# A change to a kernel

A Trainium2 kernel in raw Bass. Each change is traced through the code before it is run; then its result is given, and at the end why.

## The inputs

From the reference program:

~~~python
kernel_name = 'mk_xattn_ffn_d2_seqx_r4_0f9454'
~~~

The reference program's inputs, by name, type and shape:

~~~text
x: float32 [1, 2048, 256]
ctx_1024: float32 [1, 1601, 256]
L0_xattn_Wq: float32 [256, 128]
L0_xattn_Wk: float32 [256, 128]
L0_xattn_Wv: float32 [256, 128]
L0_xattn_Wo: float32 [128, 256]
L0_xattn_bo: float32 [256]
L0_xattn_Wfc: float32 [256, 256]
L0_xattn_ln_gamma: float32 [256]
L0_xattn_ln_beta: float32 [256]
L0_ffn_router_w: float32 [8, 256]
L0_ffn_expert_bias: float32 [8]
L0_ffn_w1: float32 [8, 512, 256]
L0_ffn_w3: float32 [8, 512, 256]
L0_ffn_w2: float32 [8, 256, 512]
L0_ffn_sw1: float32 [2, 512, 256]
L0_ffn_sw3: float32 [2, 512, 256]
L0_ffn_sw2: float32 [2, 256, 512]
L1_xattn_Wq_c: float32 [256, 256]
L1_xattn_bq_c: float32 [256]
L1_xattn_Wk_s: float32 [256, 256]
L1_xattn_bk_s: float32 [256]
L1_xattn_Wv_s: float32 [256, 256]
L1_xattn_bv_s: float32 [256]
L1_xattn_Wq_s: float32 [256, 256]
L1_xattn_bq_s: float32 [256]
L1_xattn_Wk_c: float32 [256, 256]
L1_xattn_bk_c: float32 [256]
L1_xattn_Wv_c: float32 [256, 256]
L1_xattn_bv_c: float32 [256]
L1_xattn_Wg: float32 [256, 512]
L1_xattn_bg: float32 [256]
L1_ffn_gate_W: float32 [8, 256]
L1_ffn_expert_W: float32 [8, 256, 256]
L1_ffn_out_W: float32 [256, 256]
~~~

## The kernel

This version passes the check below. Parts that the changes do not touch are left out, as marked.

~~~python
import concourse.bass as bass
from concourse import mybir
from contextlib import ExitStack
F32 = mybir.dt.float32
F32R = mybir.dt.float32r
I32 = mybir.dt.int32
ALU = mybir.AluOpType
ACT = mybir.ActivationFunctionType
AX = mybir.AxisListType.X
ds = bass.ds
P = 128
D = 256
DC = D // P
S = 2048
NT = S // P
C = 1601
NC = -(-C // P)
CP = NC * P
HA = 128
E = 8
NSH = 2
F = 512
EPS = 1e-5
BIG = 3.0e38
RT = 256
NR = (2 * S + E * (RT - 1)) // RT
def pairs(eng, n, body):
    main = (n - 2) // 2 * 2
    if main > 0:
        with eng.Fori(0, main // 2) as j:
            body(j * 2, 0, True)
            body(j * 2 + 1, 1, True)
    for i in range(main, n):
        body(i, i % 2, i + 2 < n)
def fours(eng, n, body):
    with eng.Fori(0, n // 4 - 1) as j:
        for q in range(4):
            body(j * 4 + q, q, True)
    for q in range(4):
        body(n - 4 + q, q, False)
def pairs3(eng, n, body):
    main = (n - 3) // 2 * 2
    with eng.Fori(0, main // 2) as j:
        body(j * 2, 0, 4)
        body(j * 2 + 1, 1, 4)
    for i in range(main, n):
        body(i, i % 2, n - i)
def turns(eng, n, body):
    for i in range(2, n):
        body(i, i % 2, i < n - 1)
def mm3(pe, out, wh, wl, xh, xl, first, last):
    pe.matmul(out, wh, xh, start=first, stop=False)
    pe.matmul(out, wh, xl, start=False, stop=False)
    return pe.matmul(out, wl, xh, start=False, stop=last)
def build(nc, A, out):
    top = ExitStack()
    with top:
        def sb(ctx, name, shape, dt=F32):
            return ctx.enter_context(nc.sbuf_tensor(name, shape, dt))
        def split_pair(ctx, name, shape):
            return sb(ctx, name + "_hi", shape, F32R), sb(ctx, name + "_lo", shape, F32R)
        banks = [top.enter_context(nc.psum_tensor(f"bank{i}", [P, 512], F32)) for i in range(0, 4)]
        wide = top.enter_context(nc.psum_tensor("wide", [P, 4 * 512], F32))
        X = sb(top, "X", [P, NT * D])
        ident = sb(top, "ident", [P, P])
        MV = sb(top, "MV", [P, 2 * NT])
        RSTD = sb(top, "RSTD", [P, NT])
        SHIFT = sb(top, "SHIFT", [P, NT])
        mhalf = sb(top, "mhalf", [P, NT])
        stats = sb(top, "stats", [P, 6 * NT])
        rows = sb(top, "rows", [P, 9 * D])
        GAMMA, BETA, BFC, BV_S, BV_C, BG = (rows[:, j * D:(j + 1) * D] for j in range(6))
        BIASE = rows[:, 6 * D:6 * D + E]
        cols = sb(top, "cols", [P, 16])
# ... lines 75 to 81 stand in the diff
                for s in got:
                    nc.gpsimd.sem_clear(s)
                free_sems.extend(got)
            ctx.callback(give_back)
            return got
        waiting_loads = []
        def start_loads(sp):
            for dst, dram, sem in waiting_loads:
                sp.dma_start(dst, dram.rearrange("(c p) n -> p c n", p=P)).then_inc(sem, 16)
            waiting_loads.clear()
        def blk_loads(blk, then=None):
            if waiting_loads or then:
                @blk.sync
                def _(sp):
                    start_loads(sp)
                    if then:
                        then(sp)
        def row_statistics(dve, src, st):
            def partial(g):
                for i in range(4 * g, 4 * g + 4):
                    dve.bn_stats(out=stats[:, 6 * i:6 * i + 6], in_=src[:, D * i:D * i + D]).then_inc(st, 1)
            partial(0)
            for g in range(NT // 4):
                if g + 1 < NT // 4:
                    partial(g + 1)
                dve.wait_ge(st, 8 * g + 4)
                for i in range(4 * g, 4 * g + 4):
                    dve.bn_aggr(out=MV[:, 2 * i:2 * i + 2], in_=stats[:, 6 * i:6 * i + 6]).then_inc(st, 1)
        def inverse_deviations(pool, st, ve, rs):
            for g in range(NT // 4):
                four = RSTD[:, 4 * g:4 * g + 4]
                pool.wait_ge(st, min(8 * g + 12, 2 * NT))
                pool.tensor_scalar(four, MV[:, 8 * g + 1:8 * g + 8:2], EPS, None, ALU.add).then_inc(ve, 1)
                pool.wait_ge(ve, g + 1)
                pool.tensor_tensor(four, four, mhalf[:, 0:4], ALU.pow).then_inc(rs, 1)
        def shifts(dve):
            return dve.scalar_tensor_tensor(out=SHIFT[:, :], in0=MV[:, 0::2], scalar=-1.0, in1=RSTD[:, :], op0=ALU.mult,
                                            op1=ALU.mult)
        def request(ctx, tag, spec, until_split=None):
            total = sum(kc * n for kc, n in spec.values())
            if until_split is None:
                raw = sb(ctx, tag + "raw", [P, total])
            hi, lo = split_pair(ctx, tag, [P, total])
            if until_split is not None:
                raw = sb(until_split, tag + "raw", [P, total])
            loaded = sems(ctx, " ".join(f"{tag}ld{j}" for j in range(len(spec))))
            at, off = {}, 0
            for (name, (kc, n)), sem in zip(spec.items(), loaded):
                r, h, l = (t[:, off:off + kc * n].rearrange("p (c n) -> p c n", c=kc) for t in (raw, hi, lo))
                waiting_loads.append((r, A[name], sem))
                at[name] = (h, l, r, sem)
                off += kc * n
            return at
        def split_now(tag, *groups):
            with ExitStack() as ctx:
                hi_done, lo_done = sems(ctx, f"{tag}hi {tag}lo")
                blk = ctx.enter_context(nc.Block())
                items = [m for g in groups for m in g.values()]
                blk_loads(blk)
                @blk.scalar
                def _(act):
                    for j, (hi, lo, raw, loaded) in enumerate(items):
                        act.wait_ge(loaded, 16)
                        act.activation(hi, raw, ACT.Copy).then_inc(hi_done, 1)
                @blk.vector
                def _(dve):
                    for j, (hi, lo, raw, loaded) in enumerate(items):
                        dve.wait_ge(hi_done, j + 1)
                        dve.tensor_tensor(lo, raw, hi.bitcast(F32), ALU.subtract).then_inc(lo_done, 1)
        def transpose_pass(tag, n, kc, source, products, evac, on_pool=None):
            with ExitStack() as ctx:
                t_in = sb(ctx, tag + "tin", [P, 2, kc, P])
                s_hi, s_lo = split_pair(ctx, tag + "slot", [P, 2, kc, P])
                fi, td, hd, ld, md, de = sems(ctx, " ".join(tag + s for s in "fi td hd ld md de".split()))
                blk = ctx.enter_context(nc.Block())
                blk_loads(blk)
                if on_pool:
                    blk.gpsimd(on_pool)
                @blk.vector
                def _(dve):
# ... lines 162 to 208 left out
        def request_shared(ctx, tag, e, raw):
            loaded = sems(ctx, f"{tag}ld1 {tag}ld3 {tag}ld2")
# ... lines 211 to 214 left out
        def shared_expert(tag, raw, loads, XT_hi, XT_lo, on_pool=None, after=None):
            NB, FC, TB = S // 512, F // P, 4
            W = DC * F * 2 + FC * D
            with ExitStack() as ctx:
# ... lines 219 to 222 left out
                (whi, wlo, hd, sd, gd, ghi, glo, yd, yf) = sems(
# ... lines 224 to 326 left out
        def routed_experts(table, rows_in, rows_out):
# ... lines 328 to 331 left out
            with ExitStack() as ctx:
# ... lines 333 to 340 left out
                (l0, l1, l2, xl0, xl1, td, xhi, xlo, whi, w0, w1, w2, hd, sd, gd, ghi, glo, yd, ye, ysf) = sems(
# ... lines 342 to 376 left out
                def _(pool):
                    pool.sem_inc(ysf, 2)
                    def store(j, par, half, first):
                        pool.wait_ge(ye, j + 1 + 1)
                        pool.wait_ge(yd, 1)
                        pool.dma_start(rows_out[ds(j * RT, RT), :].rearrange("(t p) d -> p t d", p=P),
                                       ys[:, par, :].rearrange("p (t d) -> p t d", d=D)).then_inc(stored_results, 16)
                        pool.wait_ge(stored_results, 16 * (j + 1))
# ... lines 385 to 517 left out
        def ingest(tag, XT_hi, XT_lo, keep=None, statistics=True):
            with ExitStack() as ctx:
                xn = keep if keep is not None else sb(ctx, tag + "xn", [P, 4 * D])
                t_in = sb(ctx, tag + "tin", [P, 4 * D]) if keep is not None else xn
                st, ve, rs, ns, xe, xo, td, hd, ld, kd = sems(
# ... lines 523 to 585 left out
        def static_pass(tag, n, src_hi, src_lo, products, act_evac, dve_evac, by_pairs=None, on_sync=None):
            with ExitStack() as ctx:
                md, ae, de, pmd, pae, pde = sems(ctx, " ".join(tag + x for x in "md ae de pmd pae pde".split()))
# ... lines 589 to 623 left out
        def attention(tag, nq, Q_hi, Q_lo, Wq_hi, Wq_lo, bq, kc, scale, nk, nk_cols, K_hi, K_lo, V_hi, V_lo, vw,
# ... lines 625 to 628 left out
            with ExitStack() as ctx:
# ... lines 630 to 638 left out
                (s_done, t_done, pv_done, q_done, thi, tlo, qhi, qlo, mx, exp_done, o_free, f_act, chain, inv_done) = sems(
# ... lines 640 to 840 left out
        def first_attention(Q_hi, Q_lo, scale, K_hi, K_lo, V_hi, V_lo, wof, router, Fx, XT_hi, XT_lo, LG, on_sync):
# ... lines 842 to 846 left out
            with ExitStack() as ctx:
# ... lines 848 to 858 left out
                (s_done, t_done, pv_done, thi, tlo, mx, exp_done, f_act, chain, inv_done) = sems(
                    ctx, " ".join("a0" + s for s in "s t pv thi tlo mx ex fa ch iv".split()))
                (with_beta, summed, cx_high, cx_split, joined, added, stat1, inv1, normal1, scaled, residual, stat2, inv2,
                 normal2, turned, high_done, low_done, logits_done, kept) = sems(
# ... lines 863 to 1109 left out
        def row_logits(tag, W, XT_hi, XT_lo, LG, bias):
            wh, wl, raw, loaded = W
            NB = S // 512
            with ExitStack() as ctx:
                by_expert = sb(ctx, tag + "by_expert", [E, S])
                wd, lgd, cpd, tpd = sems(ctx, " ".join(tag + s for s in "wd lgd cpd tpd".split()))
# ... lines 1116 to 1147 left out
        def moe_phase(ph, w12, pos, table, XT_hi, XT_lo, XN, LG, raw, loaded):
            rows_out = nc.dram_tensor("routed_results", (NR * RT, D), F32, kind="Internal").ap()
            with ExitStack() as ctx:
# ... lines 1151 to 1163 left out
                ones = sb(ctx, "ones", [P, P])
                ones_r = sb(ctx, "ones_r", [P, P], F32R)
                below = sb(ctx, "below", [P, P], F32R)
                rk, ch, xp, pm = sems(ctx, "rk rch rxp rpm")
                blk = ctx.enter_context(nc.Block())
                def wide3(t, n=NT):
                    return t.unsqueeze(2).to_broadcast([P, n, E])
                @blk.gpsimd
                def _(pool):
                    pool.iota(ranki[:, :, :], pattern=[[0, NT], [-1, E]], base=E, channel_multiplier=0).then_inc(rk, 1)
                    pool.iota(limi[:, :, :], pattern=[[0, E], [RT, E]], base=0, channel_multiplier=0).then_inc(rk, 1)
                    pool.iota(tli[:, :, :], pattern=[[1, NR + 1], [0, E]], base=0, channel_multiplier=0).then_inc(rk, 1)
                    pool.memset(ones[:, :], 1.0).then_inc(rk, 1)
                    pool.wait_ge(rk, 4)
                    pool.affine_select(out=below[:, :], in_=ones[:, :], compare_op=ALU.is_gt, fill=0.0, base=0,
                                       pattern=[[1, P]], channel_multiplier=-1).then_inc(rk, 1)
                @blk.scalar
                def _(act):
                    act.wait_ge(rk, 4)
                    act.activation(ones_r[:, :], ones[:, :], ACT.Copy).then_inc(pm, 1)
                    act.wait_ge(xp, 1)
                    act.activation(ex[:, :], dd[:, :], ACT.Exp).then_inc(xp, 1)
                @blk.tensor
                def _(pe):
                    pe.wait_ge(rk, 5)
                    pe.wait_ge(pm, 2)
                    m = chosen[:, :, :].rearrange("p i e -> p (i e)")
                    pe.matmul(banks[0][:, 0:NT * E], below[:, :], m, start=True, stop=True)
                    pe.matmul(banks[1][:, 0:NT * E], ones_r[:, :], m, start=True, stop=True).then_inc(pm, 1)
                @blk.vector
                def _(dve):
                    count = [0]
                    def link(ins):
                        count[0] += 1
                        ins.then_inc(ch, 1)
                        dve.wait_ge(ch, count[0])
                    def first_of_largest(logits, m, oh):
                        link(dve.reduce_max(m[:, :], logits, AX))
                        link(dve.tensor_tensor(t3[:, :, :], logits, wide3(m[:, :]), ALU.is_equal))
                        link(dve.tensor_tensor(t3[:, :, :], t3[:, :, :], rank[:, :, :], ALU.mult))
                        link(dve.reduce_max(tm[:, :], t3[:, :, :], AX))
                        link(dve.tensor_tensor(oh[:, :, :], rank[:, :, :], wide3(tm[:, :]), ALU.is_equal))
                    dve.wait_ge(rk, 5)
                    link(dve.tensor_copy(rank[:, :, :], ranki[:, :, :]))
                    link(dve.tensor_copy(lim[:, :, :], limi[:, :, :]))
                    link(dve.tensor_copy(tl[:, :, :], tli[:, :, :]))
                    first_of_largest(LG[:, :, :], m1, oh1)
                    link(dve.scalar_tensor_tensor(out=LG2[:, :, :], in0=oh1[:, :, :], scalar=-BIG, in1=LG[:, :, :],
                                                  op0=ALU.mult, op1=ALU.add))
                    first_of_largest(LG2[:, :, :], m2, oh2)
                    dve.tensor_tensor(dd[:, :], m2[:, :], m1[:, :], ALU.subtract).then_inc(xp, 1)
                    dve.wait_ge(pm, 1)
                    dve.tensor_tensor(chosen[:, :, :], oh1[:, :, :], oh2[:, :, :], ALU.add).then_inc(pm, 1)
                    dve.wait_ge(xp, 2)
                    link(dve.tensor_scalar(tm[:, :], ex[:, :], 1.0, None, ALU.add))
                    link(dve.reciprocal(w12[:, 0, :], tm[:, :]))
                    link(dve.tensor_tensor(w12[:, 1, :], ex[:, :], w12[:, 0, :], ALU.mult))
                    dve.wait_ge(pm, 3)
                    link(dve.memset(before[:, 0, :], 0.0))
                    for i in range(1, NT):
                        link(dve.tensor_tensor(before[:, i, :], before[:, i - 1, :], banks[1][:, (i - 1) * E:i * E],
                                               ALU.add))
                    link(dve.tensor_tensor(count_e[:, :], before[:, NT - 1, :], banks[1][:, (NT - 1) * E:NT * E], ALU.add))
                    link(dve.tensor_tensor(cmp8[:, :, :], wide3(count_e[:, :], E), lim[:, :, :], ALU.is_gt))
                    link(dve.reduce_sum(tiles_e[:, :], cmp8[:, :, :], AX))
                    link(dve.memset(first_e[:, 0:1], 0.0))
                    for e in range(1, E):
                        link(dve.tensor_tensor(first_e[:, e:e + 1], first_e[:, e - 1:e], tiles_e[:, e - 1:e], ALU.add))
                    link(dve.tensor_tensor(end_e[:, :], first_e[:, :], tiles_e[:, :], ALU.add))
                    link(dve.tensor_tensor(before[:, :, :], before[:, :, :],
                                           banks[0][:, 0:NT * E].rearrange("p (i e) -> p i e", e=E), ALU.add))
                    link(dve.scalar_tensor_tensor(out=slot[:, :, :], in0=first_e[:, :].unsqueeze(1).to_broadcast([P, NT, E]),
                                                  scalar=float(RT), in1=before[:, :, :], op0=ALU.mult, op1=ALU.add))
                    for k, oh in enumerate((oh1, oh2)):
                        link(dve.tensor_tensor(t3[:, :, :], oh[:, :, :], slot[:, :, :], ALU.mult))
                        link(dve.reduce_sum(tm[:, :], t3[:, :, :], AX))
                        link(dve.tensor_copy(pos[:, k, :], tm[:, :]))
                    link(dve.tensor_tensor(tl[:, :, :], end_e[:, :].unsqueeze(1).to_broadcast([P, NR + 1, E]),
                                           tl[:, :, :], ALU.is_le))
                    link(dve.reduce_sum(te[:, :], tl[:, :, :], AX))
# ... lines 1244 to 1255 stand in the diff
            with ExitStack() as s_ex:
                back = sb(s_ex, "back", [P, 2, NT, D])
# ... lines 1258 to 1267 stand in the diff
                                               ALU.mult).then_inc(weighed, 1)
                def combine(dve, done, n):
                    dve.wait_ge(done, n)
                    for k in range(2):
                        dve.wait_ge(weighed, (k + 1) * NT)
                        for i in range(0, NT, 4):
                            x = X[:, i * D:(i + 4) * D].rearrange("p (i d) -> p i d", d=D)
                            m = dve.tensor_tensor(x, x, back[:, k, i:i + 4, :], ALU.add)
                        if k == 0:
                            m.then_inc(done, 1)
                            dve.wait_ge(done, n + 1)
                shared_expert("s1", raw, loaded, XT_hi, XT_lo, on_pool=gather, after=combine)
        def first_row(i):
            return max(0, (2 * C * P * i + C - S) // (2 * S))
        def last_row(i):
            return min(C - 1, (2 * C * (P * i + P - 1) + C - S) // (2 * S) + 1)
        def tail(ctx, Ks, Vs, C2S, tent, touching, tent_at, raw, loaded):
            AW = D + E
            def views(k, v):
                return (k[:, 0, 0:1024].rearrange("p (c n) -> p c n", c=2 * DC),
                        k[:, 0, 1024:2048].rearrange("p (c n) -> p c n", c=2 * DC),
                        k[:, 1, 0:512].rearrange("p (c n) -> p c n", c=DC),
                        k[:, 1, 512:512 + DC * AW].rearrange("p (c n) -> p c n", c=DC),
                        k[:, 1, 1152:1152 + DC * D].rearrange("p (c n) -> p c n", c=DC),
                        v[:, 0:4, :].rearrange("p a (c n) -> p (a c) n", n=P).rearrange("p (r c) n -> p r c n", r=2),
                        v[:, 4:6, :].rearrange("p r (c n) -> p r c n", n=P))
            g_hi, e_hi, o_hi, ea_hi, eb_hi, gin_hi, xt_hi = views(Ks[0], Vs[0])
            g_lo, e_lo, o_lo, ea_lo, eb_lo, gin_lo, xt_lo = views(Ks[1], Vs[1])
            rawg, rawe, rawo, rawl = (raw[n] for n in ("L1_xattn_WgT", "expert01", "L1_ffn_out_WT", "L1_ffn_gate_WT"))
            ldg, lde, ldo, ldl = (loaded[n] for n in ("L1_xattn_WgT", "expert01", "L1_ffn_out_WT", "L1_ffn_gate_WT"))
            inter = sb(ctx, "inter", [P, 2, D])
            dif = sb(ctx, "dif", [P, 2, D])
            gl = sb(ctx, "gl", [P, 2, D])
            xn = sb(ctx, "xn3", [P, 2, D])
            mx, sm, cn, sc = (sb(ctx, n, [P, 2, 2]) for n in ("mx3", "sm3", "cn3", "sc3"))
            ex, pr, over = (sb(ctx, n, [P, 2, E]) for n in ("ex3", "pr3", "over3"))
            (w_high, w_low, ew_done, ew_high, ew_low) = sems(ctx, "w_high w_low ew_done ew_high ew_low")
            (between, copied, mixed, turned, in_high, in_low, gated, biased, squashed, moved, stat, inv, normal, x_turned,
             x_high, x_low, produced, soft, exped, added, out_done, stored) = sems(
                ctx, "between copied mixed turned in_high in_low gated biased squashed moved stat inv normal x_turned "
                     "x_high x_low produced soft exped added out_done stored")
            bI, bT, bG, bX = banks
            bA, bB = (wide[:, 0:512], wide[:, 1024:1536]), (wide[:, 512:1024], wide[:, 1536:2048])
            blk = ctx.enter_context(nc.Block())
            def tile(i):
                return slice(i * D, (i + 1) * D)
            def two(t):
                return t.rearrange("p (c n) -> p c n", c=DC)
            @blk.sync
            def _(sp):
                for i in range(NT):
                    sp.wait_ge(out_done, i + 1)
                    sp.dma_start(out[0, i * P:(i + 1) * P, :], X[:, tile(i)]).then_inc(stored, 16)
                sp.wait_ge(stored, 16 * NT)
            @blk.tensor
            def _(pe):
                def interpolate(i):
                    if i:
                        pe.wait_ge(copied, i)
                    for r in touching[i]:
                        t = tent[:, tent_at[i, r]:tent_at[i, r] + P]
                        x = slice(r * P, (r + 1) * P)
                        pe.matmul(two(bI[:, 0:D]), t, CT_hi[:, :, x], start=r == touching[i][0], stop=False)
                        m = pe.matmul(two(bI[:, 0:D]), t, CT_lo[:, :, x], start=False, stop=r == touching[i][-1])
                    m.then_inc(between, 1)
                def turn(i):
                    if i:
                        pe.wait_ge(in_low, i)
                    for c in range(DC):
                        pe.transpose(bT[:, c * P:(c + 1) * P], C2S[:, i * D + c * P:i * D + (c + 1) * P], ident[:, :])
                    pe.wait_ge(copied, i + 1)
                    for c in range(DC):
                        m = pe.transpose(bT[:, D + c * P:D + (c + 1) * P], inter[:, i % 2, c * P:(c + 1) * P], ident[:, :])
                    m.then_inc(turned, 1)
                def gate(i):
                    if i == 0:
                        pe.wait_ge(w_low, 1)
                    else:
                        pe.wait_ge(biased, i)
                    pe.wait_ge(in_low, i + 1)
# ... lines 1348 to 1588 left out
        def cross_phase():
            with ExitStack() as ph:
                C2S = sb(ph, "C2S", [P, NT * D])
                with ExitStack() as mid:
# ... lines 1593 to 1657 left out
                    (q_loaded,) = sems(mid, "q_loaded")
# ... lines 1659 to 1666 left out
                    for name, kc, n in (("L1_xattn_WgT", 2 * DC, D), ("expert01", 2 * DC, D), ("L1_ffn_out_WT", DC, D),
                                        ("L1_ffn_gate_WT", DC, E)):
                        late_at[name] = late[:, off:off + kc * n].rearrange("p (c n) -> p c n", c=kc)
                        (late_loaded[name],) = sems(mid, name + "_loaded")
                        waiting_loads.append((late_at[name], A[name], late_loaded[name]))
                        off += kc * n
                    tent_step, rows_high, rows_split = sems(mid, "tent_step rows_high rows_split")
# ... lines 1674 to 1712 left out
        with ExitStack() as ph:
            w12 = sb(ph, "w12", [P, 2, NT])
            pos = sb(ph, "pos", [P, 2, NT], mybir.dt.uint32)
            table = sb(ph, "table", [P, NR + 1], I32)
            LG = sb(ph, "LG", [P, NT, E])
            XT_hi, XT_lo = split_pair(ph, "XT0", [P, DC, S])
            Fx = sb(ph, "Fx", [P, NT * D])
            shared_raw = sb(ph, "sraw", [P, 2 * DC * F + F // P * D])
            p0 = ph.enter_context(ExitStack())
# ... lines 1722 to 1733 left out
            with ExitStack() as ctx:
                raw = sb(ctx, "raw0", [P, 2080])
                ctf = sb(ctx, "ctf", [P, DC, CP])
                ldw, ldc, ldx, ldv, ldb, hi, lo, z, mh, pd, idn, aa, st, ve, rs = sems(
# ... lines 1738 to 1861 left out
            (cleared,) = sems(at, "cleared")
            loaded = request_shared(ph, "s0", E, shared_raw)
# ... lines 1864 to 1873 left out
            moe_phase(ph, w12, pos, table, XT_hi, XT_lo, Fx, LG, shared_raw, loaded)
# ... lines 1875 to 1903 left out
~~~

## The check

Each version is built for the chip and then run in the instruction-level simulator with its race detector on. The run must end, and the outputs must be finite and agree with the reference within bounds. A version can fail by a data race, a semaphore race, a deadlock, NaN or inf, wrong values, a read of memory that it has not written, or a refusal by the build. The simulator fills memory that was never written with NaN and refuses most reads of bytes that still belong to an earlier tile.

## Change 1, to the kernel above

~~~diff
--- before.py
+++ after.py
@@ -75,7 +75,7 @@
         BO, BQC, BKS, BQS, BKC = (cols[:, 2 * j:2 * j + 2] for j in range(5))
         CT_hi, CT_lo = split_pair(top, "CT", [P, DC, CP])
         free_sems = [nc.alloc_semaphore(f"signal{i}") for i in range(140)]
-        scattered, gathered, stored_results = (nc.alloc_semaphore(n) for n in ("scattered", "gathered", "stored_results"))
+        (stored_results,) = (nc.alloc_semaphore(n) for n in ("stored_results",))
         def sems(ctx, names):
             got = [free_sems.pop(0) for _ in names.split()]
             def give_back():
@@ -1244,12 +1244,17 @@
                     link(dve.tensor_scalar(te[:, :], te[:, :], float(E - 1), None, ALU.min))
                     link(dve.tensor_copy(table[:, :], te[:, :]))
             (weighed,) = sems(ph, "weighed")
+            scattered_by = sems(ph, "scattered_even scattered_odd")
+            gathered_by = sems(ph, "gathered_even gathered_odd")
             def scatter(pool):
                 for k in range(2):
                     for i in range(NT):
+                        if k * NT + i >= 2:
+                            pool.wait_ge(scattered_by[i % 2], 16 * ((k * NT + i) // 2))
                         pool.indirect_dma_start(rows_in[:, :], bass.IndirectOffsetOnAxis(ap=pos[:, k, i:i + 1], axis=0),
-                                                XN[:, i * D:(i + 1) * D], None).then_inc(scattered, 16)
-                pool.wait_ge(scattered, 16 * 2 * NT)
+                                                XN[:, i * D:(i + 1) * D], None).then_inc(scattered_by[i % 2], 16)
+                for s in scattered_by:
+                    pool.wait_ge(s, 16 * NT)
             shared_expert("s0", raw, loaded, XT_hi, XT_lo, on_pool=scatter)
             loaded = request_shared(ph, "s1", E + 1, raw)
             routed_experts(table, rows_in, rows_out)
@@ -1258,10 +1263,13 @@
                 def gather(pool):
                     for i in range(NT):
                         for k in range(2):
+                            if i:
+                                pool.wait_ge(gathered_by[k], 16 * i)
                             pool.indirect_dma_start(back[:, k, i, :], None, rows_out[:, :],
                                                     bass.IndirectOffsetOnAxis(ap=pos[:, k, i:i + 1], axis=0))\
-                                .then_inc(gathered, 16)
-                    pool.wait_ge(gathered, 16 * 2 * NT)
+                                .then_inc(gathered_by[k], 16)
+                    for s in gathered_by:
+                        pool.wait_ge(s, 16 * NT)
                     for k in range(2):
                         for i in range(NT):
                             pool.tensor_scalar(back[:, k, i, :], back[:, k, i, :], w12[:, k, i:i + 1], None,
~~~

### Trace

1. The diff, hunk by hunk.
 - Hunk 1 replaces the three dedicated semaphores `scattered, gathered, stored_results` with `stored_results` alone.
 - Hunk 2a takes four semaphores from `free_sems` through `sems(ph, ...)`: `scattered_by` (2) and `gathered_by` (2).
 - Hunk 2b adds `if k * NT + i >= 2: pool.wait_ge(scattered_by[i % 2], ...)` before each scatter DMA. The increment goes to `scattered_by[i % 2]`, and two waits for `16 * NT` replace the one for `16 * 2 * NT`. The data are `XN`, `pos` and `rows_in`.
 - Hunk 3 adds `if i: pool.wait_ge(gathered_by[k], 16 * i)` in `gather`, moves the increment to `gathered_by[k]`, and ends with two waits for `16 * NT`. The data are `back`, `pos` and `rows_out`.

2. Names in hunk 1. `(stored_results,) = (... for n in ("stored_results",))` unpacks a generator of one element, which is legal. `store` still increments it by 16 and waits for `16 * (j + 1)`. The printed uses of `scattered` and `gathered` are all rewritten in hunks 2 and 3. Whether a left-out line names either one cannot be read here. The chip's semaphore total falls from 143 to 141.

3. Scatter count, by hand, with NT = 16. Let n = k*16 + i. Because 16 is even, i % 2 equals n % 2.
 - n = 0: no wait, even gets 16. n = 1: no wait, odd gets 16.
 - n = 2 (k=0, i=2): wait even >= 16*(2//2) = 16. One even DMA has been issued, so 16 is its full count.
 - n = 3: wait odd >= 16, with one odd DMA before it.
 - n = 15: wait odd >= 112. The earlier odd ones are 1, 3, ..., 13, seven of them, 7*16 = 112.
 - n = 16 (k=1, i=0): wait even >= 128. The earlier even ones are 0, 2, ..., 14, eight of them, 128.
 - n = 31 (k=1, i=15): wait odd >= 240. Fifteen odd ones came before, 240.
 - End: each semaphore has received 16 increments of 16, which is 256, and the waits ask for 16*16 = 256.
 Every wait asks for exactly what has already been issued to that semaphore, so none asks for something issued after it on the same queue. The deadlock question closes on `16 * ((k * NT + i) // 2)`.

4. Can a scatter wait be met by a mixture of increments? The Trainium skill, on why a DMA increments by 16, warns that two DMAs in flight on one semaphore let a later one's early completions fill an earlier one's count. Here the next DMA on a parity is issued only after all its predecessors reach their full sum, so one DMA per semaphore is in flight. Even and odd DMAs may overlap, but they count on different semaphores. The semaphore race closes on `pool.wait_ge(scattered_by[i % 2], ...)`.

5. Do overlapping scatters conflict in DRAM? At most two are in flight, for example n = 15 (k=0, i=15) and n = 16 (k=1, i=0). They read `XN` and write the rows named by `pos[:, k, i]`. The slots come from `first_e*RT + before` with the rank within the tile added, so each (token, choice) has its own row. The old loop allowed all 32 in flight; the new one permits strictly fewer overlaps. No new pair arises.

6. Does completion of the scatters still reach the readers? Formerly one wait covered 512. Now `for s in scattered_by: pool.wait_ge(s, 16 * NT)` covers both halves, and each wait needs the sum of all sixteen DMAs on its semaphore. Pool leaves `scatter` only after all 32 have landed. `routed_experts` is built after `shared_expert("s0", ...)` and so lies after that point in the block structure.

7. Gather count.
 - i = 0: k = 0 and k = 1 are issued without waiting, each on its own semaphore.
 - i = 1, k = 0: wait `gathered_by[0]` >= 16, one issued. k = 1: wait `gathered_by[1]` >= 16, one issued.
 - i = 8: wait >= 128, eight issued per k.
 - i = 15: wait >= 240, fifteen issued per k.
 - End: 256 and 256.
 One DMA per semaphore is in flight, and each writes its own slice `back[:, k, i, :]`. The following `pool.tensor_scalar(back[:, k, i, :], ...)` comes after both full waits, so all of `back` is landed. `weighed` still receives 32 increments, and `combine` waits for 16 and then 32, as before.

8. Could the added Pool waits starve another engine? The waits depend only on Pool's own earlier DMAs. These need `pos`, finished in the earlier block, and the DRAM rows. No vector or tensor increment stands in the printed scatter path. In `gather` the consumer is `combine`, which waits on Pool, while Pool waits on nothing of DVE. No cycle forms. Any further Pool work within `shared_expert` is left out; the old body also held Pool until every DMA had landed.

9. State of recycled semaphores. Is each of the four at 0 at first use? The Trainium skill says that a DMA semaphore must be 0 at its first DMA use. `sems` pops from the front of the list, and an entry returns only through `give_back`, which first issues `nc.gpsimd.sem_clear(s)`. The first increment and wait of the four are also on Pool, later in its program. For clears on the way out, every increment of the four has been awaited by Pool itself at 256 before `ph` closes, and Pool performs the clear. No other engine waits on them. Clear against wait is therefore ordered by one sequencer.

10. Mixed histories: may a semaphore once used by compute or by an SP load now count a Pool DMA? The skill asks to dedicate one semaphore to DMA, and during their lifetime these four serve only Pool DMAs. It does not say that an earlier cleared use is a fault. The three dedicated names leave some doubt that the printed lines cannot settle, since all three served Pool DMAs.

11. Pool depth. Four more entries stay out of `free_sems` until `ph` ends. Within `moe_phase` the printed holders are 1 (`weighed`), 4, 3 + 3 (`request_shared`), 4 (`rk ch xp pm`), and then 9 or 20 for the block in progress. That is 44 even if all are added, plus outer holders partly left out, against 140. An empty-list pop is not in sight. Later phases get the same FIFO with its order shifted by four, and every entry returned is cleared.

12. Syntax and scope. `scattered_by[i % 2]` and `gathered_by[k]` index Python lists with Python integers. Both lists are bound before `scatter` and `gather` run, and the increments remain 16. No shape or memory size changes.

13. Weighing. The riskiest new access is a scatter DMA reusing `scattered_by[i % 2]`, where a wrong count would deadlock or mix increments. It is closed by `16 * ((k * NT + i) // 2)`, which equals the increments issued at n = 2, 16 and 31. What remains is the move of Pool DMA counters into a recycled pool. The forecast is a version that only throttles the indirect DMAs and passes.

Verdict before the run: it passes the check (chance of passing: 85 in 100).

### Result

The version passed the check. It also gave the right result on a Trainium2 chip.

## Why change 1 passed

A near version failed with a semaphore race:

~~~text
SemaphoreRace: Pool (I-3790) waits for semaphore $240 scattered >= 16, which can be met by Pool (I-3784) (incremented it to 16) and also by Pool (I-3787) (incremented it to 32): on hardware the wait may pass after either.
~~~

From that version to this one:

~~~diff
--- before.py
+++ after.py
@@ -76,5 +76,5 @@
         CT_hi, CT_lo = split_pair(top, "CT", [P, DC, CP])
         free_sems = [nc.alloc_semaphore(f"signal{i}") for i in range(140)]
-        scattered, gathered, stored_results = (nc.alloc_semaphore(n) for n in ("scattered", "gathered", "stored_results"))
+        (stored_results,) = (nc.alloc_semaphore(n) for n in ("stored_results",))
         def sems(ctx, names):
             got = [free_sems.pop(0) for _ in names.split()]
@@ -1245,12 +1245,15 @@
                     link(dve.tensor_copy(table[:, :], te[:, :]))
             (weighed,) = sems(ph, "weighed")
+            scattered_by = sems(ph, "scattered_even scattered_odd")
+            gathered_by = sems(ph, "gathered_even gathered_odd")
             def scatter(pool):
                 for k in range(2):
                     for i in range(NT):
                         if k * NT + i >= 2:
-                            pool.wait_ge(scattered, 16 * (k * NT + i - 1))
+                            pool.wait_ge(scattered_by[i % 2], 16 * ((k * NT + i) // 2))
                         pool.indirect_dma_start(rows_in[:, :], bass.IndirectOffsetOnAxis(ap=pos[:, k, i:i + 1], axis=0),
-                                                XN[:, i * D:(i + 1) * D], None).then_inc(scattered, 16)
-                pool.wait_ge(scattered, 16 * 2 * NT)
+                                                XN[:, i * D:(i + 1) * D], None).then_inc(scattered_by[i % 2], 16)
+                for s in scattered_by:
+                    pool.wait_ge(s, 16 * NT)
             shared_expert("s0", raw, loaded, XT_hi, XT_lo, on_pool=scatter)
             loaded = request_shared(ph, "s1", E + 1, raw)
@@ -1261,10 +1264,11 @@
                     for i in range(NT):
                         for k in range(2):
-                            if 2 * i + k >= 2:
-                                pool.wait_ge(gathered, 16 * (2 * i + k - 1))
+                            if i:
+                                pool.wait_ge(gathered_by[k], 16 * i)
                             pool.indirect_dma_start(back[:, k, i, :], None, rows_out[:, :],
                                                     bass.IndirectOffsetOnAxis(ap=pos[:, k, i:i + 1], axis=0))\
-                                .then_inc(gathered, 16)
-                    pool.wait_ge(gathered, 16 * 2 * NT)
+                                .then_inc(gathered_by[k], 16)
+                    for s in gathered_by:
+                        pool.wait_ge(s, 16 * NT)
                     for k in range(2):
                         for i in range(NT):
~~~

The place most easily broken is the wait that throttles the indirect DMAs. In the near version every scatter counted on `scattered`, and at n = 2 Pool waited with `pool.wait_ge(scattered, 16 * (k * NT + i - 1))`, that is for 16, with two DMAs in flight. The message says that this wait can be met by I-3784 or by I-3787. These are likely the DMAs of n = 0 and n = 1.

The Trainium skill gives the rule: DMAs sharing a semaphore in flight can fill each other's count when a wait asks for part of the total; its advice is one semaphore per in-flight slot.

The passing version does this. `pool.wait_ge(scattered_by[i % 2], 16 * ((k * NT + i) // 2))` asks for everything already issued on that parity: 16 at n = 2, 128 at n = 16, 240 at n = 31. One DMA per semaphore is therefore in flight, and only the full sum meets the wait. `pool.wait_ge(gathered_by[k], 16 * i)` does the same for each k, where the near version waited with `16 * (2 * i + k - 1)` on the shared `gathered`. Its gather race is not shown by the message. The closing waits for `16 * NT` = 256 on each semaphore cover all 32 DMAs.

The trace in hindsight. Steps 3 and 4 decided it for the scatter and step 7 for the gather: each wait equals the sum already issued on its semaphore. Recounted, 16, 112, 128, 240 and 256 hold, as do 143 to 141 semaphores in step 2 and 44 holders in step 11. Steps 2, 8, 9 and 11 leaned partly on left-out lines: other uses of the old names, the rest of `shared_expert`, earlier users of recycled semaphores, and outer holders. The pass settles for the checker that no old name remains in use, that the pool does not run empty and that the recycled semaphores raise no race; the chip run gave the right result too. It does not prove every chip timing; there the argument rests on the skill's rule.

To carry over. When a wait for part of the issued total is added to throttle DMAs, check that every increment the wait does not count is ordered after the wait or after the increments it counts. Here each semaphore has only one DMA in flight, so that every wait asks for the full sum issued on it so far; a wait for one DMA's count on a shared counter that leaves two unordered DMAs in flight can be met by either.
